# A change to a kernel

A Trainium2 kernel in raw Bass. Each change is traced through the code before it is run; then its result is given, and at the end why.

## The inputs

From the reference program:

~~~python
kernel_name = 'mk_gnn_resnorm_d4_gnn_r16_5ad15f'
~~~

The reference program's inputs, by name, type and shape:

~~~text
x: float32 [3125, 128]
src: int32 [103125]
dst: int32 [103125]
edge_weight: float32 [103125]
L0_gnn_Wq: float32 [128, 128]
L0_gnn_bq: float32 [128]
L0_gnn_Wk: float32 [128, 128]
L0_gnn_bk: float32 [128]
L0_gnn_Wv: float32 [128, 128]
L0_gnn_bv: float32 [128]
L0_gnn_Wo: float32 [128, 128]
L0_gnn_bo: float32 [128]
L0_gnn_ln1_g: float32 [128]
L0_gnn_ln1_b: float32 [128]
L0_gnn_W1: float32 [128, 512]
L0_gnn_b1: float32 [512]
L0_gnn_W2: float32 [512, 128]
L0_gnn_b2: float32 [128]
L0_gnn_ln2_g: float32 [128]
L0_gnn_ln2_b: float32 [128]
L1_gnn_W_self: float32 [2, 128, 128]
L1_gnn_b_self: float32 [2, 128]
L1_gnn_W_neigh: float32 [2, 128, 128]
L1_gnn_b_neigh: float32 [2, 128]
L1_gnn_layer_bias: float32 [2, 128]
L1_gnn_W_agg: float32 [128, 128]
L1_gnn_b_agg: float32 [128]
L2_gnn_W1l: float32 [128, 128]
L2_gnn_b1l: float32 [128]
L2_gnn_W1r: float32 [128, 128]
L2_gnn_b1r: float32 [128]
L2_gnn_a1: float32 [4, 32]
L2_gnn_c1: float32 [128]
L2_gnn_g1: float32 [128]
L2_gnn_be1: float32 [128]
L2_gnn_W2l: float32 [128, 128]
L2_gnn_b2l: float32 [128]
L2_gnn_W2r: float32 [128, 128]
L2_gnn_b2r: float32 [128]
L2_gnn_a2: float32 [4, 32]
L2_gnn_c2: float32 [128]
L2_gnn_g2: float32 [128]
L2_gnn_be2: float32 [128]
L2_gnn_W3l: float32 [128, 128]
L2_gnn_b3l: float32 [128]
L2_gnn_W3r: float32 [128, 128]
L2_gnn_b3r: float32 [128]
L2_gnn_a3: float32 [1, 128]
L2_gnn_c3: float32 [128]
L2_gnn_g3: float32 [128]
L2_gnn_be3: float32 [128]
L3_gnn_W: float32 [128, 128]
L3_gnn_b: float32 [128]
L3_gnn_gamma: float32 [128]
L3_gnn_beta: float32 [128]
~~~

## The kernel

This version passes the check below. Parts that the changes do not touch are left out, as marked.

~~~python
from contextlib import ExitStack
import concourse.bass as bass
import concourse.mybir as mybir
F32 = mybir.dt.float32
I32 = mybir.dt.int32
ALU = mybir.AluOpType
ACT = mybir.ActivationFunctionType
BF16 = mybir.dt.bfloat16
X_AXIS = mybir.AxisListType.X
P = 128
N_NODES = 3125
N_EDGES = 103125
D = 128
BLOCKS = -(-N_NODES // P)
GROUP = 4
WIDE = GROUP * D
GROUPS = -(-BLOCKS // GROUP)
LINE = D + 4
BLOCKS_PAD = GROUPS * GROUP
NODES_PAD = BLOCKS_PAD * P
# ... lines 21 to 27 left out
BODY_GROUPS = BODY // GROUP
# ... lines 29 to 52 left out
A_SLOTS = 6
A_BANK = 2
# ... lines 55 to 59 left out
A_LINE = 2 * P + A_DUMPS * 2 * WIN
# ... lines 61 to 71 left out
PORTION = 32
PORTIONS = STEPS // PORTION
PORTION_GROUPS = PORTION // GROUP
RESET_AT, FIRST_AT, LAST_AT, SAME_AT, FIRST01_AT = 0, P + 1, 2 * P + 1, 3 * P + 1, 4 * P + 1
# ... lines 76 to 81 stand in the diff
LOCALS = 8
FETCHED = 4
RING_PORTIONS = 3
assert STEPS % PORTION == 0 and PORTION_GROUPS == 8 and PORTIONS % RING_PORTIONS == 2
SLOPE = 0.2
LN_EPS = 1e-5
class Count:
    def __init__(self, sem):
        self.sem, self.base = sem, 0
    def at(self, n):
        return n + self.base
    def advance(self, n):
        self.base += n
class Builder:
    def __init__(self, nc, ctx, ins, out):
        self.nc, self.ctx, self.ins, self.out = nc, ctx, ins, out
        self.counts = {}
        self.names = 0
    def sb(self, ctx, name, shape, dt=F32, side="left"):
        self.names += 1
        return ctx.enter_context(self.nc.sbuf_tensor(f"{name}_{self.names}", shape, dt, side=side))
# ... lines 103 to 111 left out
    def bank(self, b):
        return self.ps[:, b * 512:(b + 1) * 512]
class Chain:
    def __init__(self, eng, count):
        self.eng, self.count, self.n = eng, count, 0
# ... lines 117 to 124 left out
def over_groups(t):
    return t.rearrange("p (k d) -> p k d", d=D)
HALVES = ((0, 4), (4, GROUPS))
class Sweeps:
    def __init__(self, B, *stages, orders={}, beside=None):
        halves = HALVES if len(stages) > 1 else ((0, GROUPS),)
        turns = [(s, h) for s in range(len(stages)) for h in range(len(halves))]
        def order_of(which):
            return [(step, g) for s, h in orders.get(which, turns) for step in stages[s] if step[1] == which for g in range(*halves[h])]
        self.beside = beside
        self.ordered = {e: order_of(e) for e in ("tensor", "vector", "scalar", "sync")}
        self.place = {(step[0], g): (e, i + 1) for e, order in self.ordered.items() for i, (step, g) in enumerate(order)}
        self.sems = {e: B.count("sweep_" + e) for e in self.ordered}
# ... lines 138 to 151 left out
    def done(self):
        for e, order in self.ordered.items():
            self.sems[e].advance(len(order) * (16 if e == "sync" else 1))
# ... lines 155 to 162 left out
class GroupSteps(Sweeps):
    def __init__(self, B, steps, pieces):
        super().__init__(B, steps)
        self.groups = pieces.groups
        for e in self.ordered:
            self.ordered[e] = [(step, g) for g in self.groups for step in steps if step[1] == e]
        self.place = {(step[0], g): (e, i + 1) for e, order in self.ordered.items() for i, (step, g) in enumerate(order)}
        first = steps[0][3]
        def when_summed(eng, g):
            eng.wait_ge(pieces.used.sem, pieces.used.at(PIECES * (self.groups.index(g) + 1)))
            return first(eng, g)
        for i, (step, g) in enumerate(self.ordered["vector"]):
            if step is steps[0]:
                self.ordered["vector"][i] = ((step[0], step[1], step[2], when_summed), g)
        self.of_group = {g: [at for at, (step, of) in enumerate(self.ordered["tensor"]) if of == g] for g in self.groups}
    def tensor(self, eng, n):
        place, piece = divmod(n, PIECES)
# ... lines 180 to 182 left out
        (name, e, after, emit), g = self.ordered["tensor"][at]
# ... lines 184 to 188 left out
        for at in self.of_group[self.groups[-1]]:
            self.one(eng, at)
class Loads:
    def __init__(self, B, pairs):
        self.pairs, self.landed = pairs, B.count("load_beside")
    def issue(self, eng):
        for dst, src in self.pairs:
            eng.dma_start(dst, src, allow_slow_non_contiguous=True).then_inc(self.landed.sem, 16)
# ... lines 197 to 200 left out
def grp(t, g, width=WIDE):
    return t[:, bass.ds(g * width, width)]
def store_step(name, table, lo, src, after):
    return (name, "sync", after, lambda eng, g: eng.dma_start(
        node_rows(table, lo, D)[:, g * GROUP:(g + 1) * GROUP, :], over_groups(grp(src, g))))
def lined(t):
    return t.rearrange("p (k c) -> p k c", c=LINE)
def row_of_nodes(row):
    return row[:, :].rearrange("p (o d) -> p o d", o=1).to_broadcast([P, GROUP, D])
def row_part(xl, g):
# ... lines 211 to 216 stand in the diff
            c = g * WIDE + k * D
            ins = eng.transpose(B.ps[:, c:c + D], src[:, c:c + D], B.ident[:, :])
        return ins
    def keep(eng, g):
        return eng.activation(grp(dst, g), grp(B.ps, g), ACT.Copy)
    return [(name + ".turn", "tensor", after, turn), (name, "scalar", [name + ".turn"], keep)]
def matmul_step(name, B, parts, after):
    def mm(eng, g):
        for k in range(GROUP):
            c = g * WIDE + k * D
# ... lines 227 to 231 left out
def add_row_step(name, dst, src, row, op, after):
    def f(eng, g):
        r = row[:, :].rearrange("p (o d) -> p o d", o=1).to_broadcast([P, GROUP, D])
        return eng.tensor_tensor(over_groups(grp(dst, g)), over_groups(grp(src, g)), r, op)
    return (name, "vector", after, f)
def add_step(name, dst, a, b, after, op=ALU.add):
# ... lines 238 to 248 left out
def layernorm_steps(B, name, dst, src, after, gamma=None, beta=None):
    st, mv, rs = B.ln_stats, B.ln_mean_var, B.ln_rstd
    def stats(eng, g):
# ... lines 252 to 260 left out
        return eng.activation(grp(rs, g, GROUP), var, ACT.Sqrt, bias=B.eps[:, 0:1])
# ... lines 262 to 283 left out
    steps = [(name + ".stats", "vector", after, stats),
# ... lines 285 to 293 left out
def load(B, pairs):
    landed = B.count("load")
    with B.nc.Block() as block:
        @block.sync
        def _(eng):
            for dst, src in pairs:
                eng.dma_start(dst, src, allow_slow_non_contiguous=True).then_inc(landed.sem, 16)
# ... lines 301 to 313 left out
class EdgeOrder:
    CHECKS = 3
    def __init__(self, B, ctx, tab, dst_f, step_f, ones):
        self.B, self.tab, self.dst_f, self.step_f, self.ones = B, tab, dst_f, step_f, ones
        self.keys = NODES_PAD // P
        self.counters = B.dram("counters", [NODES_PAD + P, 1])
        self.placed = {k: B.dram("placed_" + k, [EDGES_PER_ROW * P, 1], ap.dtype) for k, ap in tab.items()}
        self.ve, self.pe, self.follow_in = B.count("order_ve"), B.count("order_pe"), B.count("order_follow")
        self.follow = B.sb(ctx, "follow", [P, EDGES_PER_ROW], I32)
        self.falls = B.sb(ctx, "falls", [P, EDGES_PER_ROW])
        self.n_falls = B.sb(ctx, "n_falls", [P, 1])
        self.flag = B.sb(ctx, "flag", [P, 1], I32)
        self.before, self.after = B.sb(ctx, "before", [P, P]), B.sb(ctx, "after", [P, P])
        self.edge_p = B.sb(ctx, "edge_p", [P, 1])
        self.zero = B.sb(ctx, "zero_row", [P, self.keys + 1])
# ... lines 329 to 333 left out
    def compare(self, eng):
# ... lines 335 to 340 left out
        eng.tensor_reduce(self.n_falls[:, :], self.falls[:, :], X_AXIS, ALU.add).then_inc(self.ve.sem, 1)
# ... lines 342 to 352 left out
def sort_edges_if_needed(B, order):
    nc = B.nc
    tab, keys, counters, placed = order.tab, order.keys, order.counters, order.placed
    flag, before, after, edge_p, zero = order.flag, order.before, order.after, order.edge_p, order.zero
    token, wait_holder = B.count("sort_token").sem, B.count("sort_wait_holder").sem
    moved_in = [B.count(f"sort_moved{j}").sem for j in range(5)]
    with ExitStack() as ctx:
        row_i = B.sb(ctx, "row_i", [P, P], I32)
        row, same, part = (B.sb(ctx, n, [P, P]) for n in ("row", "same", "part"))
        col = {k: B.sb(ctx, "col_" + k, [P, 1], ap.dtype) for k, ap in tab.items()}
        key, count, rank, total, later, place = (
# ... lines 364 to 412 left out
        back = [dma_step(lambda c, k=k: (copy[k][:, :], placed[k].rearrange("(p j) o -> p (j o)", p=P))) for k in tab]
# ... lines 414 to 453 left out
class FirstQueries:
    def __init__(self, B, parts_ctx, ctx):
        w = {n: B.ins["L0_gnn_" + n] for n in ("Wq", "Wk", "Wv", "bq", "bk", "bv")}
        self.table = B.dram("kv", [NODES_PAD, 2 * D])
        self.q = q = B.sb(parts_ctx, "q", [P, GROUPS * WIDE], side="right")
        k_, v_, xt = (B.sb(ctx, n, [P, GROUPS * WIDE], side="right") for n in ("k", "v", "xt"))
        wt = {n: B.sb(ctx, n, [P, D], side="right") for n in w}
        self.loads = Loads(B, [(wt[n][:, :], w[n] if n[0] == "W" else rows_of(w[n], D)) for n in w])
        steps = transpose_steps(B, "xt", B.x, xt, [])
        before = "xt"
        for dst, c in ((q, "q"), (k_, "k"), (v_, "v")):
            steps.append(matmul_step(c + "mm", B, [(xt, wt["W" + c][:, :])], [before]))
            steps.append(add_row_step(c, dst, B.ps, wt["b" + c], ALU.add, [c + "mm"]))
            before = c
        steps += [store_step("store_k", self.table, 0, k_, ["k"]), store_step("store_v", self.table, D, v_, ["v"])]
        self.sweeps = Sweeps(B, steps)
# ... lines 470 to 472 left out
def lay_out_edges(B, queries):
    nc = B.nc
    ins = B.ins
# ... lines 476 to 479 left out
    B.keys = B.dram("keys", [L + 2, 1])
    keys = B.keys.tensor
    flat = {"src": ins["src"], "dst": ins["dst"], "w": ins["edge_weight"]}
    with ExitStack() as ctx:
# ... lines 484 to 508 left out
        gat = B.count("edge_gather")
# ... lines 510 to 514 left out
        order = EdgeOrder(B, order_ctx, tab, dst_f, step_f, ones)
# ... lines 516 to 617 left out
        with nc.Block() as block:
            @block.gpsimd
            def _(eng):
                n = 0
                for k in rows:
                    for c in range(STEP_COLS):
                        eng.indirect_dma_start(rows[k][:, c, :], None, tab[k][:, :],
                                               bass.IndirectOffsetOnAxis(ap=chunk_i[:, c:c + 1], axis=0)
                                               ).then_inc(gat.sem, 16)
                        n += 1
                eng.dma_start(block_of_step.rearrange("(c p) -> p c", p=P), block_f[:, :],
                              allow_slow_non_contiguous=True).then_inc(gat.sem, 16)
                n += 1
                eng.wait_ge(gat.sem, gat.at(16 * n))
# ... lines 632 to 637 left out
        B.tab = tab
# ... lines 639 to 655 left out
                eng.tensor_copy(src_f[:, :, :], rows["src"][:, :, :])
# ... lines 657 to 690 left out
def field(value, shift, values, most, unit=1):
    over = value // (1 << shift) if shift else value
    return (over % values).with_bounds(min_val=0, max_val=most) * unit
class BlockRegisters:
    def __init__(self, B, eng, groups):
        self.B, self.eng = B, eng
        self.regs = [eng.alloc_register(f"block{B.fresh()}") for q in range(groups)]
# ... lines 698 to 702 left out
        return self.eng.snap(self.regs[at], min_val=0, max_val=(1 << 30) - 1)
# ... lines 704 to 708 left out
def gather_rows(B, eng, slots, table, width, s, sems):
# ... lines 710 to 715 left out
class AdjacencySteps:
    def __init__(self, B, ctx):
        self.lo, self.at, self.w = (B.sb(ctx, n, [P, A_PAD]) for n in ("adj_lo", "adj_at", "adj_w"))
        self.iota = B.sb(ctx, "adj_iota", [P, SPAN])
        u16 = mybir.dt.uint16
        self.pe_table = B.sb(ctx, "adj_pe_table", [1, A_STEPS], mybir.dt.uint8)
        self.evac_table = B.sb(ctx, "adj_evac_table", [1, A_STEPS // 2], u16)
        self.end_table = B.sb(ctx, "adj_end_table", [1, BLOCKS], u16)
# ... lines 724 to 748 left out
        at, lo, dst = (B.sb(ctx, n, [P, A_COLS, P]) for n in ("a_at", "a_lo", "a_dst"))
# ... lines 750 to 889 left out
                eng.tensor_scalar(lo_i[:, :, :], rows["src"][:, :, :], P - 1, None, ALU.bitwise_and)
                link(eng.tensor_scalar(hi_i[:, :, :], rows["src"][:, :, :], 7, None, ALU.arith_shift_right))
# ... lines 892 to 929 left out
def dot_scores_and_adjacency(B, A, table, heads, queries, logits, loads):
# ... lines 931 to 933 left out
    with ExitStack() as ctx:
# ... lines 935 to 940 left out
        at = B.sb(ctx, "at_hot", [P, A_HOTS, A_GROUP, SPAN])
# ... lines 942 to 946 left out
        hots, weighed, summed, copied, room, stored = (
# ... lines 948 to 954 left out
        with nc.Block() as block:
# ... lines 956 to 966 left out
            def _(eng):
                eng.sem_inc(room.sem, 2)
                loads.issue(eng)
                end = eng.alloc_register(f"end{B.fresh()}")
                lines = stage[:, :].rearrange("p (h l) -> p h l", l=A_LINE)
                with eng.Fori(0, BLOCKS) as b:
                    eng.load(end, A.end_table[0:1, bass.ds(b, 1)])
                    eng.wait_ge(copied.sem, eng.snap(end, min_val=1, max_val=A_STEPS // 2) + copied.at(A_SLOTS))
                    eng.dma_start(B.adj[bass.ds(b * P, P), :].rearrange("p (h d) -> p h d", d=P),
                                  lines[:, :, bass.ds((b % 2) * P, P)]).then_inc(stored.sem, 16)
# ... lines 977 to 983 left out
            def _(eng):
# ... lines 985 to 998 left out
                def keep(n, q):
                    eng.dma_start(over_groups(B.spool[bass.ds(n * P, P), :]), group_rows(q, D)).then_inc(kept[q].sem, 16)
# ... lines 1001 to 1040 left out
            def _(eng):
                eng.sem_inc(zed.sem, RING_GROUPS * 2)
                def make_adjacency_hots(n, slot):
# ... lines 1044 to 1052 left out
                    ins.then_inc(weighed.sem, 1)
                for n in range(2):
                    make_adjacency_hots(n, n)
                with eng.Fori(0, RING_TURNS) as i:
                    for q in range(RING_GROUPS):
# ... lines 1058 to 1066 left out
                        eng.tensor_reduce(logits[:, bass.ds(n * (GROUP * heads), GROUP * heads)],
                                          zz.rearrange("p (m d) -> p m d", d=dim), X_AXIS, ALU.add).then_inc(zed.sem, 1)
            @block.tensor
            def _(eng):
# ... lines 1071 to 1077 left out
                with eng.Fori(0, RING_TURNS) as i:
                    for q in range(RING_GROUPS):
# ... lines 1080 to 1093 left out
                        eng.wait_ge(weighed.sem, weighed.at(1) + n)
                        for k in range(A_GROUP):
                            j = (q % 2) * A_GROUP + k
                            if k % 2 == 0:
                                eng.wait_ge(copied.sem, copied.at(2 + k // 2) + n * A_PAIRS)
                                after = field(slots[j // 4], 8 * (j % 4) + 4, 8, A_SLOTS - 1, 512) + A_BANK * 512
# ... lines 1100 to 1140 left out
PIECES = BLOCKS // HI_PIECE
RING = 4
LAST_FIRST = [GROUPS - 1] + list(range(GROUPS - 1))
class AdjacencyPieces:
    def __init__(self, B, ctx, side="left", groups=range(GROUPS)):
        self.B, self.groups = B, list(groups)
        self.tile = B.sb(ctx, "piece", [P, RING, GROUP, HI_PIECE, P], side=side)
        self.loaded = [B.count(f"piece{r}") for r in range(RING)]
        self.used = B.count("piece_used")
        self.order = [(g, c) for g in self.groups for c in range(PIECES)]
# ... lines 1151 to 1161 left out
def adjacency_pass(B, x, pieces, beside=None, then=None):
# ... lines 1163 to 1195 left out
    for r in range(RING):
        loaded[r].advance(16 * len(range(r, len(pieces.order), RING)))
    used.advance(len(pieces.order))
    if then:
        then.done()
class BesideFirstPass:
    TURN_AFTER, LAST_TURN_AFTER, COUNT_AFTER = 0, 3, 8
    LINKS = 33
# ... lines 1204 to 1210 stand in the diff
            B.count("portion_" + n) for n in ("ve", "pe", "dma", "stored", "turn", "copied", "summed"))
        self.flags = B.dram("portion_flags", [2, STEPS_PAD])
        keys = STEP_COLS * (P + 2)
        self.kr = gat.xl[:, 0:keys].rearrange("p (c k) -> p c k", c=STEP_COLS)
        self.ones, self.upper = (gat.xl[:, keys + j * P:keys + (j + 1) * P] for j in range(2))
        self.masks = gat.sums[:, 0:STEP_COLS * MASK_WIDE].rearrange("p (c w) -> p c w", c=STEP_COLS)
        self.flag = B.sb(ctx, "flag01", [P, 2, STEP_COLS])
        self.flag_row = B.sb(ctx, "flag_row", [PORTIONS, 2, PORTION])
        self.both = B.sb(ctx, "both", [PORTIONS, PORTION])
        self.rows = gat.xl[0:PORTIONS, keys + 2 * P:keys + 2 * P + ROW_WIDE]
        self.zero = B.sb(ctx, "p_zero", [P, BLOCKS])
        self.first = B.sb(ctx, "first_local", [1, PORTIONS])
        self.tot, self.end, self.lane, self.step = (B.sb(ctx, "node_" + n, [P, BLOCKS]) for n in ("tot", "end", "lane", "step"))
        self.end_i, self.part_i = (B.sb(ctx, "node_" + n, [P, BLOCKS], I32) for n in ("end_i", "part_i"))
    def bank(self, lo, n):
        return self.B.ps[:, self.BANK * 512 + lo:self.BANK * 512 + lo + n]
    def tensor(self, eng, n):
        B = self.B
# ... lines 1229 to 1242 left out
        B, ve, dma, stored = self.B, self.ve, self.dma, self.stored
# ... lines 1244 to 1266 left out
    def vector(self, eng):
        B, ve, dma, pe = self.B, self.ve, self.dma, self.pe
        kr, masks, flag, rows, both = self.kr, self.masks, self.flag, self.rows, self.both
        tot, end, end_i, part_i = self.tot, self.end, self.end_i, self.part_i
# ... lines 1271 to 1310 left out
        go, through = self.flag_row[:, 0, :], self.flag_row[:, 1, :]
        each_head = both[:, :].rearrange("p (o s) -> p o s", o=1).to_broadcast([PORTIONS, MOST_HEADS, PORTION])
        def heads_at(at):
            return rows[:, at:at + MOST_HEADS * OPEN].rearrange("p (h s) -> p h s", h=MOST_HEADS)
# ... lines 1315 to 1320 left out
        link(eng.tensor_scalar(rows[:, GO_BWD_AT:GO_BWD_AT + PORTION - 1], go[:, 1:PORTION], -1.0, BIG, ALU.add, ALU.mult))
        link(eng.memset(both[:, PORTION - 1:PORTION], 0.0))
        link(eng.tensor_tensor(both[:, 0:PORTION - 1], go[:, 1:PORTION], through[:, 0:PORTION - 1], ALU.mult))
# ... lines 1324 to 1334 stand in the diff
        self.ve.advance(self.LINKS)
        self.pe.advance(1)
        self.dma.advance(16 * (STEP_COLS + 1))
# ... lines 1338 to 1342 left out
def gat_pass(B, table, heads, att, xt, xl, own, w_r, b_r, make_end):
# ... lines 1344 to 1347 left out
    HOTS, MIXES = 4, 4
    OPS, TURNED, KEPT, SCORED = 24, 6, 5, 2 * PORTION_GROUPS + 1
    BEHIND = PORTION_GROUPS + PORTION_GROUPS // 2
    ASKED_FOR = STEP_GROUPS + 3
    with ExitStack() as ctx:
# ... lines 1353 to 1358 left out
        hot = B.sb(ctx, "vhot", [P, MIXES, WIDE])
# ... lines 1360 to 1377 left out
        asked_index, hot_made, asked, zed, reduced = (
            B.count("gat_" + n) for n in ("index", "hot", "asked", "zed", "reduced"))
        soft, turned, kept, stored = (B.count("gat_" + n) for n in ("soft", "turned", "kept", "stored"))
# ... lines 1381 to 1387 stand in the diff
            return g * NODE_OPS + k
        def run_portions(eng, emit):
            with eng.Fori(0, 1):
# ... lines 1391 to 1419 left out
        with nc.Block() as block:
            @block.gpsimd
            def _(eng):
# ... lines 1423 to 1435 left out
                for b in range(BLOCKS):
# ... lines 1437 to 1439 left out
                    eng.indirect_dma_start(B.got[:, b, :, :].rearrange("p j h -> p (j h)"), None, B.maxima,
                                           bass.IndirectOffsetOnAxis(ap=B.node_at[:, b:b + 1], axis=0)).then_inc(picked[b >= HALVES[1][0] * GROUP].sem, 16)
# ... lines 1442 to 1481 left out
            def _(eng):
                def ask(p, slot):
                    eng.activation(index[:, slot, :], B.edge_src[:, bass.ds(p * PORTION, PORTION)], ACT.Copy).then_inc(asked_index.sem, 1)
                def make_hot(v, m):
# ... lines 1486 to 1491 left out
                    eng.activation(hot[:, v % MIXES, :], hot[:, v % MIXES, :], ACT.Relu, bias=B.part[:, 2:3], scale=-4.0).then_inc(hot_v.sem, 1)
# ... lines 1493 to 1536 left out
                eng.activation(B.sums[:, GROUPS * WIDE:(GROUPS + 1) * WIDE], B.ps[:, last:last + WIDE], ACT.Copy).then_inc(moved.sem, 1)
# ... lines 1538 to 1541 left out
            def _(eng):
# ... lines 1543 to 1560 left out
                def portion(p, slot, turn, scored, weighed):
# ... lines 1562 to 1629 left out
                    def weigh(v, m, of):
                        eng.wait_ge(used.sem, used.at(1) + m)
                        weights = in_portion(alpha[:, :], v).rearrange("p s (h o) -> p s h o", o=1)
# ... lines 1633 to 1640 left out
                    for q in range(PORTION_GROUPS):
                        n = p * PORTION_GROUPS + q
                        zz = z[:, q % 2, :]
                        if scored:
# ... lines 1645 to 1647 left out
                            eng.tensor_tensor(over_groups(zz), over_groups(B.bank(ASK_BANK + q % 2)), lined(rows[:, slot, q, :])[:, :, 0:D], ALU.add).then_inc(zed.sem, 1)
# ... lines 1649 to 1656 left out
                        if scored:
                            eng.wait_ge(reduced.sem, reduced.at(2 * q + 1) + p * SCORED)
                            eng.tensor_reduce(in_portion(lg[:, slot, 0:R], q), zz.rearrange("p (k h d) -> p k h d", k=GROUP, h=heads),
                                              X_AXIS, ALU.add).then_inc(reduced.sem, 1)
# ... lines 1661 to 1667 left out
                        if summed(p, q, 1):
                            back = 1 if q + 1 >= BEHIND - PORTION_GROUPS else 2
# ... lines 1670 to 1676 left out
                def node_targets():
# ... lines 1678 to 1682 left out
                    row = b_r[:, :].rearrange("p (o d) -> p o d", o=1).to_broadcast([P, GROUP, D])
# ... lines 1684 to 1829 left out
class LastWeights:
    LINKS = 11
    def __init__(self, B, ctx, heads, own):
        self.B, self.heads, self.own = B, heads, own
        self.we, self.ws, self.top, self.tot, self.new = (
            B.sb(ctx, n, [P, BLOCKS_PAD * heads]) for n in ("we", "ws", "top", "tot", "new"))
        self.none = B.sb(ctx, "none", [P, BLOCKS_PAD])
        self.picked = [B.count(f"gat_picked{half}") for half in range(2)]
        self.small, self.exps = B.count("gat_small"), B.count("gat_exps")
# ... lines 1839 to 1846 left out
    def vector(self, eng):
        B, heads, own = self.B, self.heads, self.own
# ... lines 1849 to 1870 left out
    def done(self):
        for half, blocks in enumerate((HALVES[0][1] * GROUP, BLOCKS - HALVES[1][0] * GROUP)):
            self.picked[half].advance(16 * blocks)
        self.small.advance(self.LINKS)
# ... lines 1875 to 1883 stand in the diff
        self.none, self.shift = (scratch[:, 5 * n + j * BLOCKS_PAD:5 * n + (j + 1) * BLOCKS_PAD] for j in range(2))
        self.picked = [B.count(f"gat_picked{half}") for half in range(2)]
        self.small, self.exps, self.vec, self.root, self.normed, self.turned, self.kept, self.made, self.stored = (
# ... lines 1887 to 1901 stand in the diff
    def scalar(self, eng):
        B, wt, h, heads, place = self.B, self.wt, self.h, self.heads, self.place
        for half, (a, b) in enumerate(HALVES):
# ... lines 1905 to 1907 left out
        for half, (a, b) in enumerate(HALVES):
            eng.wait_ge(self.vec.sem, self.vec.at(place["aggr", b - 1]))
            var = B.ln_mean_var[:, a * GROUP * 2:b * GROUP * 2].rearrange("p (k c) -> p k c", c=2)[:, :, 1]
            eng.activation(B.ln_rstd[:, a * GROUP:b * GROUP], var, ACT.Sqrt, bias=B.eps[:, 0:1]).then_inc(self.root.sem, 1)
            eng.wait_ge(self.vec.sem, self.vec.at(place["shift", a]))
# ... lines 1913 to 1923 left out
        eng.activation(grp(self.h, g), self.B.bank(g), ACT.Relu, scale=self.wt["g_col"][:, 0:1], bias=self.wt["be_col"][:, 0:1]
                       ).then_inc(self.kept.sem, 1)
    def vector(self, eng):
        B, wt, following, heads, own, xl, h = self.B, self.wt, self.following, self.heads, self.own, self.xl, self.h
        w, top, tot, new, none, picked = self.w, self.top, self.tot, self.new, self.none, self.picked
        small, exps, vec, made, place, order, SMALL = (
# ... lines 1930 to 1939 left out
        def did(ins, key):
            emitted.append(key)
            ins.then_inc(vec.sem, 1)
        def wait_for(key, g):
            eng.wait_ge(vec.sem, vec.at(place[key, g]))
        def smalls(half, lo, hi):
# ... lines 1946 to 1961 left out
            link(eng.tensor_tensor(w[:, :, at], w[:, :, at], tot[:, at].rearrange("p (o n) -> p o n", o=1).to_broadcast(
                [P, 2, (hi - lo) * heads]), ALU.mult))
            assert n[0] == SMALL * (half + 1)
        def weigh(dst, j, g):
            m = GROUP * heads
# ... lines 1967 to 1975 stand in the diff
            for g in range(a, b):
                lines = row_part(xl, g).rearrange("p k (h d) -> p k h d", h=heads)
                own_weight = grp(w[:, 1, :], g, GROUP * heads).rearrange("p (k h o) -> p k h o", k=GROUP, o=1)
                did(eng.tensor_tensor(lines, lines, own_weight.to_broadcast([P, GROUP, heads, dim]), ALU.mult), ("s", g))
            for g in range(a, b):
                wait_for("s", g)
# ... lines 1982 to 1991 stand in the diff
            for g in range(a, b):
                wait_for("stats", g)
                for k in range(GROUP):
                    ins = eng.bn_aggr(B.ln_mean_var[:, bass.ds((g * GROUP + k) * 2, 2)], B.ln_stats[:, bass.ds((g * GROUP + k) * 6, 6)])
                did(ins, ("aggr", g))
        def norms(a, b):
# ... lines 1998 to 2000 left out
            did(eng.reciprocal(rs, rs), ("inv", a))
            wait_for("inv", a)
            mean = B.ln_mean_var[:, a * GROUP * 2:b * GROUP * 2].rearrange("p (k c) -> p k c", c=2)[:, :, 0]
# ... lines 2004 to 2024 stand in the diff
        smalls(1, c * GROUP, d * GROUP)
        norms(a, b)
        sums(c, d)
        norms(c, d)
        bias_and_linear_part()
        assert emitted == order
    def tensor(self, eng):
        B, h = self.B, self.h
        def turn(g):
            eng.wait_ge(self.normed.sem, self.normed.at(g + 1))
            for k in range(GROUP):
                c = g * WIDE + k * D
                ins = eng.transpose(B.ps[:, c:c + D], h[:, c:c + D], B.ident[:, :])
            ins.then_inc(self.turned.sem, 1)
        def make(g):
# ... lines 2040 to 2047 stand in the diff
                make(g - 1)
        make(GROUPS - 1)
    def done(self):
        for half, blocks in enumerate((HALVES[0][1] * GROUP, BLOCKS - HALVES[1][0] * GROUP)):
            self.picked[half].advance(16 * blocks)
        self.small.advance(self.SMALL * len(HALVES))
        for c in (self.exps, self.root):
            c.advance(len(HALVES))
        self.vec.advance(len(self.order))
# ... lines 2057 to 2059 left out
def segment_softmax(B, heads, scale, logits, extra):
# ... lines 2061 to 2069 left out
    with ExitStack() as ctx:
# ... lines 2071 to 2076 left out
        row = B.sb(ctx, "row", [1, 4 * R + 1])
# ... lines 2078 to 2092 left out
        with nc.Block() as block:
# ... lines 2094 to 2099 left out
            def _(eng):
                eng.wait_ge(early.sem, early.at(16 * EARLY))
                eng.tensor_tensor(reset[:, 0:split], key[:, 1:split + 1], key[:, 0:split], ALU.subtract).then_inc(apart.sem, 1)
# ... lines 2103 to 2149 left out
            def _(eng):
# ... lines 2151 to 2196 left out
                for j in range(n_batch):
# ... lines 2198 to 2201 left out
                    eng.tensor_tensor(lg[:, t, :, :], lg[:, t, :, :], top, ALU.subtract).then_inc(ve.sem, 1)
# ... lines 2203 to 2209 left out
def value_pass(B, heads, extra, extra_width):
    nc = B.nc
    dim = D // heads
    with ExitStack() as ctx:
        vals = B.sb(ctx, "vals", [P, BODY_GROUPS, WIDE])
        hot = B.sb(ctx, "vhot", [P, BODY_GROUPS, GROUP, P])
# ... lines 2216 to 2227 left out
        with nc.Block() as block:
# ... lines 2229 to 2236 left out
            def _(eng):
                eng.wait_ge(blank.sem, blank.at(1))
                with eng.Fori(0, TURNS) as i:
                    for q in range(BODY_GROUPS):
# ... lines 2241 to 2244 left out
                        eng.activation(hot_b[:, q, :, :], hot[:, q, :, :], ACT.Copy).then_inc(halved.sem, 1)
# ... lines 2246 to 2260 left out
            def _(eng):
# ... lines 2262 to 2264 left out
                with eng.Fori(0, TURNS) as i:
                    for q in range(BODY_GROUPS):
                        n = i * BODY_GROUPS + q
                        eng.wait_ge(used.sem, used.at(1) + n)
                        one_hot(B, eng, hot[:, q, :, :], n * GROUP).then_inc(hot_made.sem, 1)
# ... lines 2270 to 2306 left out
    sums = B.extra_sums[:, 0:BLOCKS, :]
# ... lines 2308 to 2326 left out
def attention_layer(B, queries, parts_ctx, allocate):
    w = {k: B.ins["L0_gnn_" + k] for k in ("Wo", "bo", "ln1_g", "ln1_b",
                                          "W1", "b1", "W2", "b2", "ln2_g", "ln2_b")}
    heads, hidden = 8, 4
    with ExitStack() as ctx:
# ... lines 2332 to 2337 left out
        vec = {n: B.sb(ctx, n, [P, D]) for n in ("bo", "b2", "ln1_g", "ln1_b", "ln2_g", "ln2_b")}
# ... lines 2339 to 2361 left out
        agg, tr = tiles[0:2]
        h1 = tiles[2:6]
        xt, inv_row, scratch = tiles[4], tiles[5], tiles[3]
# ... lines 2365 to 2377 left out
        before = "ht"
# ... lines 2379 to 2392 left out
        def fetch(eng):
# ... lines 2394 to 2397 left out
            eng.dma_start(B.maxima.rearrange("(l s) c -> l (s c)", s=STEPS).rearrange("l (j n) -> l j n", n=width),
                          zeros.to_broadcast([P, PORTIONS, width])).then_inc(cleared.sem, 16)
# ... lines 2400 to 2408 left out
        orders = {"tensor": [(OUT, 0), (OUT, 1), (TURNED, 0), (INNER, 0), (TURNED, 1), (INNER, 1), (SECOND, 0), (SECOND, 1)],
                  "scalar": [(OUT, 0), (OUT, 1), (FIRST, 0), (TURNED, 0), (FIRST, 1), (INNER, 0), (TURNED, 1), (INNER, 1),
                             (SECOND, 0), (SECOND, 1)]}
        node_sweeps(B, out, first, turned, inner, second, orders=orders, beside=fetch)
        loads.done()
def gcn_layers(B, tiles, weights, gat, table):
    ins = B.ins
    agg, tr, h, _, trx, inv_row = tiles
    raw, wt, bias, b_out, pieces = weights.raw, weights.turned, weights.bias, weights.b_out, weights.pieces
# ... lines 2418 to 2422 left out
    def means(l):
        return [add_step("sum", agg, B.ps, trx, []),
                add_step("mean", tr, agg, inv_row, ["sum"], ALU.mult),
                matmul_step("mm", B, [(trx, wt[f"self{l}"][:, :]), (tr, wt[f"neigh{l}"][:, :])], ["mean"])]
    def features(l):
        return [add_row_step("pre", agg, B.ps, bias[l][0], ALU.add, ["mm"]), leaky_step("h", h, agg, ["pre"])]
    node_sweeps(B, means(0), features(0) + transpose_steps(B, "xt", h, trx, ["h"]), beside=pieces.fetch_first)
    adjacency_pass(B, h, pieces)
    end = [add_row_step("o", agg, B.ps, b_out, ALU.add, ["mm2"]),
           add_step("res", B.x, B.x, agg, ["o"])]
    end += layernorm_steps(B, "x", B.x, B.x, ["res"])
    end += transpose_steps(B, "gt", B.x, gat.h, ["x"])
    end += [matmul_step("lmm", B, [(gat.h, gat.weights[1]["Wl"][:, :])], ["gt"]),
            ("l", "vector", ["lmm"], lambda eng, g: eng.tensor_tensor(
                row_part(gat.xl, g), over_groups(grp(B.ps, g)), row_of_nodes(gat.weights[1]["bl"]), ALU.add)),
            ("l.a", "vector", ["l"], lambda eng, g: eng.tensor_tensor(
                over_groups(grp(agg, g)), row_part(gat.xl, g), row_of_nodes(gat.weights[1]["lin"]), ALU.mult)),
            ("l.sum", "vector", ["l.a"], lambda eng, g: eng.tensor_reduce(
                linear_part(gat.xl, g, 4), grp(agg, g).rearrange("p (k h d) -> p k h d", k=GROUP, h=4), X_AXIS, ALU.add)),
            ("store", "sync", ["l.sum"], lambda eng, g: eng.dma_start(
                node_rows(table, 0, LINE)[:, g * GROUP:(g + 1) * GROUP, :], lined(grp(gat.xl, g, GROUP * LINE))))]
    node_sweeps(B, means(1), features(1) + transpose_steps(B, "ht", h, tr, ["h"])
                + [matmul_step("mm2", B, [(tr, wt["out"][:, :])], ["ht"])], end)
class GcnWeights:
    def __init__(self, B, ctx):
        ins = B.ins
        self.raw = {k: B.sb(ctx, k, [P, D], side="right") for k in ("self0", "self1", "neigh0", "neigh1", "out")}
        self.turned = {k: B.sb(ctx, k + "_t", [P, D], side="right") for k in self.raw}
        self.bias = {l: [B.sb(ctx, f"bias{l}{j}", [P, D], side="right") for j in range(3)] for l in range(2)}
        self.b_out = B.sb(ctx, "b_out", [P, D], side="right")
        self.pieces = AdjacencyPieces(B, ctx, "right")
        self.pairs = [(self.raw[f"{n}{l}"][:, :], ins[f"L1_gnn_W_{n}"][l]) for n in ("self", "neigh") for l in range(2)]
        self.pairs += [(self.raw["out"][:, :], ins["L1_gnn_W_agg"]), (self.b_out[:, :], rows_of(ins["L1_gnn_b_agg"], D))]
        self.pairs += [(self.bias[l][j][:, :], rows_of(ins["L1_gnn_" + n][l], D))
                       for l in range(2) for j, n in enumerate(("b_self", "b_neigh", "layer_bias"))]
class GatTiles:
    def __init__(self, B, ctx):
        self.xl = B.sb(ctx, "xl", [P, BLOCKS_PAD * LINE])
        self.sums = B.sb(ctx, "moved_sums", [P, max((GROUPS + 1) * WIDE, STEP_COLS * MASK_WIDE)])
        B.sums = self.sums[:, 0:(GROUPS + 1) * WIDE]
        self.h = self.sums[:, WIDE:(GROUPS + 1) * WIDE]
        self.weights = {layer: {n: B.sb(ctx, f"gat{layer}_{n}", [P, D]) for n in ("Wl", "Wr", "bl", "br", "a", "c", "g", "be")}
                        for layer in (1, 2, 3)}
        self.pairs = []
        for layer, wt in self.weights.items():
            for n, tile in wt.items():
                w = B.ins[f"L2_gnn_{n[0]}{layer}{n[1:]}" if n in ("Wl", "Wr", "bl", "br") else f"L2_gnn_{n}{layer}"]
# ... lines 2470 to 2475 stand in the diff
                wt[n + "_col"] = B.sb(ctx, f"gat{layer}_{n}_col", [P, 1])
# ... lines 2477 to 2489 stand in the diff
            we, ws = weighed.we, weighed.ws
            last.allocate()
            loads = Loads(B, last.pairs)
            def fetch(eng):
# ... lines 2494 to 2502 left out
            steps = node_row_steps(B, "root_row", last.root_row, last.tr, last.ones, B.root_degree, [])
            steps += [scale_heads_step("e", h, h, we, heads, []),
                      ("s", "vector", [], lambda eng, g: eng.tensor_tensor(
# ... lines 2506 to 2514 stand in the diff
            end += transpose_steps(B, "t", B.x, last.tr, ["x", "root_row"])
            end += [("a", "scalar", ["x"], scaled)]
            node_sweeps(B, steps, end, beside=fetch)
            loads.done()
class LastLayer:
    def __init__(self, B, ctx):
        self.B, self.ctx = B, ctx
    def allocate(self):
        B, ctx = self.B, self.ctx
        self.a, self.tr, self.root_row = (B.sb(ctx, n, [P, GROUPS * WIDE], side="right") for n in ("na", "ntr", "root_row"))
        self.wt = {n: B.sb(ctx, "n_" + n, [P, D], side="right") for n in ("W", "b", "gamma", "beta")}
# ... lines 2526 to 2535 left out
def normalised_gcn_layer(B, last, a):
    tr, wt = last.tr, last.wt
# ... lines 2538 to 2543 left out
    steps = [add_step("s", a, B.ps, last.root_row, [], ALU.mult),
# ... lines 2545 to 2548 left out
    end = layernorm_steps(B, "ln", a, a, ["gelu"], wt["gamma"], wt["beta"])
# ... lines 2550 to 2552 left out
    adjacency_pass(B, last.a, last.pieces, then=GroupSteps(B, steps + gelu + end, last.pieces))
def build(nc, ins, out):
    with ExitStack() as ctx:
        B = Builder(nc, ctx, ins, out)
        B.ps = ctx.enter_context(nc.psum_tensor("sums", [P, 8 * 512], F32))
        B.x = B.sb(ctx, "x", [P, GROUPS * WIDE])
        B.ident = B.sb(ctx, "ident", [P, P])
        B.zeros = B.sb(ctx, "zeros", [P, 512], mybir.dt.bfloat16)
        B.iota = B.sb(ctx, "iota", [P, P])
        B.eps = B.sb(ctx, "eps", [P, 1])
        B.part = B.sb(ctx, "part", [P, 3])
        B.edge_src, B.edge_local = (B.sb(ctx, n, [P, STEPS_PAD]) for n in ("edge_src", "edge_local"))
        B.first_hot = B.sb(ctx, "first_hot", [P, 2, PORTIONS])
        B.node_at = B.sb(ctx, "node_at", [P, BLOCKS], I32)
        B.maxima_needed = B.sb(ctx, "maxima_needed", [P, BLOCKS], I32)
        B.has_edges = B.sb(ctx, "has_edges", [P, BLOCKS])
        B.got = B.sb(ctx, "got", [P, BLOCKS, 2, 4])
        B.index_ring = B.sb(ctx, "index_ring", [P, RING_STEPS], I32)
        B.blocks = B.sb(ctx, "blocks", [1, STEPS_PAD], mybir.dt.uint8)
        B.ln_stats = B.sb(ctx, "ln_stats", [P, BLOCKS_PAD * 6])
        B.ln_mean_var = B.sb(ctx, "ln_mean_var", [P, BLOCKS_PAD * 2])
        B.ln_rstd = B.sb(ctx, "ln_rstd", [P, BLOCKS_PAD])
        B.degree, B.degree_1, B.inv_degree, B.root_degree = (
            B.sb(ctx, n, [P, BLOCKS_PAD]) for n in ("degree", "degree_1", "inv_degree", "root_degree"))
        B.extra_sums = B.sb(ctx, "extra_sums", [P, BLOCKS_PAD, EXTRA])
        B.spool = B.dram("spool", [STEP_GROUPS * P, WIDE])
        B.local_rows = B.dram("local_rows", [STEPS_PAD * P], BF16)
        B.adj = B.dram("adj", [BLOCKS * P, A_WIDE])
        B.masks = B.dram("masks", [STEPS, MASK_WIDE])
        B.row_masks = B.dram("row_masks", [PORTIONS, ROW_WIDE])
        B.maxima = B.dram("maxima", [P * STEPS, 8])
        table = B.dram("gat", [NODES_PAD, LINE])
# ... lines 2585 to 2588 left out
        with ExitStack() as gat_ctx:
            with ExitStack() as node_ctx:
# ... lines 2591 to 2596 left out
                gat = GatTiles(B, gat_ctx)
# ... lines 2598 to 2615 left out
~~~

## The check

Each version is built for the chip and then run in the instruction-level simulator with its race detector on. The run must end, and the outputs must be finite and agree with the reference within bounds. A version can fail by a data race, a semaphore race, a deadlock, NaN or inf, wrong values, a read of memory that it has not written, or a refusal by the build. The simulator fills memory that was never written with NaN and refuses most reads of bytes that still belong to an earlier tile.

## Change 1, to the kernel above

~~~diff
--- before.py
+++ after.py
@@ -76,6 +76,7 @@
 MASK_WIDE = 5 * P + 1
 OPEN = PORTION + 1
 MOST_HEADS = 4
+GAT_HEADS = ((1, 4), (2, 4), (3, 1))
 FWD_AT, BWD_AT, SUM_AT, GO_FWD_AT = (j * MOST_HEADS * OPEN for j in range(4))
 GO_BWD_AT, GO_SUM_AT = GO_FWD_AT + PORTION, GO_FWD_AT + 2 * PORTION
 ROW_WIDE = GO_FWD_AT + 3 * PORTION
@@ -211,6 +212,13 @@
     return lined(grp(xl, g, GROUP * LINE))[:, :, 0:D]
 def linear_part(xl, g, heads):
     return lined(grp(xl, g, GROUP * LINE))[:, :, D:D + heads]
+def linear_sums(B, a, b, heads):
+    return B.bank(GROUPS)[:, a * GROUP * MOST_HEADS:b * GROUP * MOST_HEADS].rearrange("p (k h) -> p k h", h=MOST_HEADS)[:, :, 0:heads]
+def linear_matmuls(B, eng, x, g, lin_w, heads):
+    for k in range(GROUP):
+        at = (g * GROUP + k) * MOST_HEADS
+        ins = eng.matmul(B.bank(GROUPS)[:, at:at + heads], x[:, g * WIDE + k * D:g * WIDE + (k + 1) * D], lin_w[:, 0:heads], start=True, stop=True)
+    return ins
 def transpose_steps(B, name, src, dst, after):
     def turn(eng, g):
         for k in range(GROUP):
@@ -1204,7 +1212,7 @@
     BANK = 7
     def __init__(self, B, ctx, gat, turned, biases):
         loads = Loads(B, gat.pairs)
-        self.rows_of_layers = [(wt["a"], wt["lin"]) for wt in gat.weights.values()]
+        self.layers = [(gat.weights[layer], heads) for layer, heads in GAT_HEADS]
         self.B, self.turned, self.biases, self.loads = B, turned, biases, loads
         assert len(turned) == 5 and len(biases) == 4
         self.ve, self.pe, self.dma, self.stored, self.turn, self.copied, self.summed = (
@@ -1324,11 +1332,16 @@
         link(eng.tensor_scalar(heads_at(BWD_AT)[:, :, 0:PORTION - 1], each_head[:, :, 0:PORTION - 1], -1.0, BIG, ALU.add, ALU.mult))
         link(eng.tensor_copy(self.zero[:, 0:1], self.zero[:, 1:2]))
         self.loads.wait(eng)
-        for a, lin in self.rows_of_layers:
-            ins = eng.tensor_scalar(lin[:, :], a[:, :], SLOPE, None, ALU.mult)
+        eng.tensor_scalar(self.layers[0][0]["lin"][:, :], self.layers[0][0]["a"][:, :], SLOPE, None, ALU.mult)
+        for wt, heads in self.layers[1:]:
+            ins = eng.scalar_tensor_tensor(out=wt["lin"][:, :], in0=wt["a"][:, :], scalar=SLOPE, in1=wt["Wl"][:, :], op0=ALU.mult, op1=ALU.mult)
         link(ins)
-        for a, lin in self.rows_of_layers:
-            ins = eng.tensor_scalar(a[:, :], a[:, :], 1.0 - SLOPE, None, ALU.mult)
+        for wt, heads in self.layers[1:]:
+            ins = eng.tensor_reduce(wt["lin_w"][:, 0:heads], wt["lin"][:, :].rearrange("p (h d) -> p h d", h=heads), X_AXIS, ALU.add)
+        for wt, heads in self.layers:
+            eng.tensor_scalar(wt["a"][:, :], wt["a"][:, :], 1.0 - SLOPE, None, ALU.mult)
+            eng.tensor_tensor(wt["bl"][:, :], wt["bl"][:, :], wt["c"][:, :], ALU.add)
+            ins = eng.tensor_tensor(wt["br"][:, :], wt["br"][:, :], wt["c"][:, :], ALU.subtract)
         link(ins)
         assert link.n == self.LINKS
     def done(self):
@@ -1381,7 +1394,7 @@
         hot_v, mixed, used, moved, blank = (B.count("gat_" + n) for n in ("hot_v", "mixed", "used", "moved", "blank"))
         wait_holder, whole = B.count("wait_holder"), B.count("maxima_whole")
         picked = [B.count(f"gat_picked{half}") for half in range(2)]
-        end = make_end(z[:, :, :].rearrange("p s w -> p (s w)"), hot)
+        end = make_end(z[:, :, :].rearrange("p s w -> p (s w)"))
         targets, of_nodes = (B.count("gat_" + n) for n in ("targets", "of_nodes"))
         NODE_OPS = 5
         def node_op(g, k):
@@ -1875,9 +1888,9 @@
         self.exps.advance(1)
 class NextTable:
     SMALL = 9
-    def __init__(self, B, scratch, products, wt, following, heads, own, next_heads, xl, h, table):
+    def __init__(self, B, scratch, wt, following, heads, own, next_heads, xl, h, table):
         self.B, self.wt, self.following, self.heads, self.own, self.xl, self.h, self.table = B, wt, following, heads, own, xl, h, table
-        self.products, self.next_heads = products, next_heads
+        self.next_heads = next_heads
         n = BLOCKS_PAD * heads
         self.w = scratch[:, 0:2 * n].rearrange("p (j n) -> p j n", j=2)
         self.top, self.tot, self.new = (scratch[:, (2 + j) * n:(3 + j) * n] for j in range(3))
@@ -1887,15 +1900,15 @@
             B.count("gat_" + n) for n in ("small", "exps", "vec", "root", "normed", "flip", "flipped", "made", "table"))
         order = []
         for a, b in HALVES:
-            order += [(n, g) for n in ("e", "s", "sum", "c", "stats", "aggr") for g in range(a, b)]
+            order += [(n, g) for n in ("e", "s", "sum", "stats", "aggr") for g in range(a, b)]
             order += [("inv", a), ("shift", a)]
-        for g in range(GROUPS + 2):
-            order += [(n, g - back) for back, n in ((0, "xl"), (1, "product"), (2, "lin")) if 0 <= g - back < GROUPS]
+        for a, b in HALVES:
+            order += [("xl", g) for g in range(a, b)] + [("lin", a)]
         self.order = order
         self.place = {key: i + 1 for i, key in enumerate(order)}
     def sync(self, eng):
         for g in range(GROUPS):
-            eng.wait_ge(self.vec.sem, self.vec.at(self.place["lin", g]))
+            eng.wait_ge(self.vec.sem, self.vec.at(self.place["lin", max(a for a, b in HALVES if a <= g)]))
             eng.dma_start(node_rows(self.table, 0, LINE)[:, g * GROUP:(g + 1) * GROUP, :], lined(grp(self.xl, g, GROUP * LINE))
                           ).then_inc(self.stored.sem, 16)
         eng.wait_ge(self.stored.sem, self.stored.at(16 * GROUPS))
@@ -1967,9 +1980,6 @@
             f = grp(w[:, j, :], g, m).rearrange("p (m o) -> p m o", o=1).to_broadcast([P, m, dim])
             rows = grp(dst, g).rearrange("p (m d) -> p m d", m=m)
             return eng.tensor_tensor(rows, rows, f, ALU.mult)
-        def add_row(g, src, row):
-            r = row[:, :].rearrange("p (o d) -> p o d", o=1).to_broadcast([P, GROUP, D])
-            return over_groups(src), r
         def sums(a, b):
             for g in range(a, b):
                 did(weigh(h, 0, g), ("e", g))
@@ -1982,10 +1992,6 @@
                 did(eng.tensor_tensor(over_groups(grp(h, g)), over_groups(grp(h, g)), row_part(xl, g), ALU.add), ("sum", g))
             for g in range(a, b):
                 wait_for("sum", g)
-                src, row = add_row(g, grp(h, g), wt["c"])
-                did(eng.tensor_tensor(src, src, row, ALU.add), ("c", g))
-            for g in range(a, b):
-                wait_for("c", g)
                 for k in range(GROUP):
                     ins = eng.bn_stats(B.ln_stats[:, bass.ds((g * GROUP + k) * 6, 6)], h[:, bass.ds(g * WIDE + k * D, D)])
                 did(ins, ("stats", g))
@@ -2004,21 +2010,13 @@
             did(eng.scalar_tensor_tensor(out=self.shift[:, blocks], in0=mean, scalar=-1.0, in1=rs, op0=ALU.mult, op1=ALU.mult),
                 ("shift", a))
         def bias_and_linear_part():
-            after = 1 if self.next_heads == 1 else GROUP
-            for g in range(GROUPS + 2):
-                if g < GROUPS:
+            after = self.next_heads
+            for a, b in HALVES:
+                for g in range(a, b):
                     eng.wait_ge(made.sem, made.at(g + 1))
                     did(eng.tensor_tensor(row_part(xl, g), over_groups(B.bank(g)), row_of_nodes(following["bl"]), ALU.add), ("xl", g))
-                if 0 <= g - 1 < GROUPS:
-                    wait_for("xl", g - 1)
-                    if g - 1 >= GROUP:
-                        wait_for("lin", g - 1 - GROUP)
-                    did(eng.tensor_tensor(over_groups(self.products[:, (g - 1) % GROUP, :]), row_part(xl, g - 1),
-                                          row_of_nodes(following["lin"]), ALU.mult), ("product", g - 1))
-                if 0 <= g - 2:
-                    wait_for("product", g - 2)
-                    did(eng.tensor_reduce(linear_part(xl, g - 2, after), self.products[:, (g - 2) % GROUP, :].rearrange(
-                        "p (k h d) -> p k h d", k=GROUP, h=after), X_AXIS, ALU.add), ("lin", g - 2))
+                lines = lined(xl[:, a * GROUP * LINE:b * GROUP * LINE])[:, :, D:D + after]
+                did(eng.tensor_copy(lines, linear_sums(B, a, b, after)), ("lin", a))
         (a, b), (c, d) = HALVES
         smalls(0, a * GROUP, b * GROUP)
         sums(a, b)
@@ -2040,8 +2038,10 @@
             eng.wait_ge(self.kept.sem, self.kept.at(g + 1))
             for k in range(GROUP):
                 c = g * WIDE + k * D
-                ins = eng.matmul(B.ps[:, c:c + D], h[:, c:c + D], self.following["Wl"][:, :], start=True, stop=True)
-            ins.then_inc(self.made.sem, 1)
+                eng.matmul(B.ps[:, c:c + D], h[:, c:c + D], self.following["Wl"][:, :], start=True, stop=True)
+            if g == HALVES[1][0]:
+                eng.wait_ge(self.vec.sem, self.vec.at(self.place["lin", 0]))
+            linear_matmuls(B, eng, h, g, self.following["lin_w"], self.next_heads).then_inc(self.made.sem, 1)
         for g in range(GROUPS):
             turn(g)
             if g:
@@ -2470,6 +2470,7 @@
                 self.pairs.append((tile[:, :], w if n in ("Wl", "Wr") else rows_of(w, D)))
         for wt in self.weights.values():
             wt["lin"] = B.sb(ctx, "gat_lin", [P, D])
+            wt["lin_w"] = B.sb(ctx, "gat_lin_w", [P, MOST_HEADS])
         for layer in (1, 2):
             wt = self.weights[layer]
             for n in ("g", "be"):
@@ -2477,13 +2478,13 @@
             self.pairs += [(wt[n + "_col"][:, :], B.ins[f"L2_gnn_{n}{layer}"].rearrange("(c p) -> p c", p=P)) for n in ("g", "be")]
 def gatv2_layers(B, gat, table, last):
     xl, h, weights = gat.xl, gat.h, gat.weights
-    for layer, heads in ((1, 4), (2, 4), (3, 1)):
+    for layer, heads in GAT_HEADS:
         wt = weights[layer]
         with ExitStack() as lctx:
             own = B.sb(lctx, "own", [P, BLOCKS_PAD * heads])
             weighed = LastWeights(B, lctx, heads, own) if layer == 3 else None
-            def make_end(scratch, products):
-                return weighed or NextTable(B, scratch, products, wt, weights[layer + 1], heads, own, 4 if layer == 1 else 1, xl, h, table)
+            def make_end(scratch):
+                return weighed or NextTable(B, scratch, wt, weights[layer + 1], heads, own, 4 if layer == 1 else 1, xl, h, table)
             gat_pass(B, table, heads, wt["a"], h, xl, own, wt["Wr"], wt["br"], make_end)
             if layer < 3:
                 continue
@@ -2506,9 +2507,8 @@
                           row_part(xl, g), row_part(xl, g),
                           grp(ws, g, GROUP).rearrange("p (k o) -> p k o", o=1).to_broadcast([P, GROUP, D]), ALU.mult)),
                       ("sum", "vector", ["e", "s"], lambda eng, g: eng.tensor_tensor(
-                          over_groups(grp(h, g)), over_groups(grp(h, g)), row_part(xl, g), ALU.add)),
-                      add_row_step("c", h, h, wt["c"], ALU.add, ["sum"])]
-            steps += layernorm_steps(B, "ln", h, h, ["c"], wt["g"], wt["be"])
+                          over_groups(grp(h, g)), over_groups(grp(h, g)), row_part(xl, g), ALU.add))]
+            steps += layernorm_steps(B, "ln", h, h, ["sum"], wt["g"], wt["be"])
             steps += [("h", "scalar", ["ln"], lambda eng, g: eng.activation(grp(h, g), grp(h, g), ACT.Relu))]
             end = [add_step("res", B.x, B.x, h, ["h"])]
             end += layernorm_steps(B, "x", B.x, B.x, ["res"])
~~~

### Trace

1. Hunks in order.
- `GAT_HEADS` constant: layers 1, 2 and 3 with 4, 4 and 1 heads.
- `linear_sums` and `linear_matmuls`: new PSUM use of `B.bank(GROUPS)`, 4 columns per block.
- `BesideFirstPass.__init__`: `self.layers` replaces `rows_of_layers`.
- `BesideFirstPass.vector`: `lin` changes for layers 2 and 3, `lin_w` is new, `bl += c`, `br -= c`.
- `gat_pass` and `NextTable.__init__`: `products` goes.
- `order` and `sync`: key "c" goes, "product" goes, "lin" becomes one entry per half.
- `sums`: the bias-row add goes.
- `bias_and_linear_part`: a PSUM copy per half replaces multiply and reduce.
- `make`: extra matmuls, a wait on `vec`, and `made` moved to the last extra matmul.
- `GatTiles`: three `[P, 4]` tiles.
- `gatv2_layers`: loop and `make_end` signature, and the last layer's "c" step goes.

2. Arithmetic of the bias fold. Does adding `c` to `bl` reproduce the removed add? The table becomes h·Wl + bl + c. The layer result is `h * w0` plus `xl * own_weight`, and `w` was multiplied by the inverse total `tot`. The weights, own edge included, sum to one, so `c` appears once. Scores use xl + targets, and targets take `br - c`, so c cancels inside the nonlinearity. Layer 1's table is made in `gcn_layers` with `gat.weights[1]["bl"]`, after the first pass, so it holds the folded bias too. All three layers lose their own "c" add and all three have folded rows.

3. Arithmetic of the linear part. Old: sum over d of SLOPE·a_d·xl_d. New for layers 2 and 3: h·(sum over d of SLOPE·a_d·Wl[:, d]), without the bl term. The missing term is one constant per head for every source, own edge included, and softmax drops it. For layer 1 the term with c is likewise constant. The `lin` of layer 1 is still SLOPE·a, which `l.a` in `gcn_layers` reads. No other printed line reads `lin` of layers 2 and 3. `a` is multiplied by 1 − SLOPE only after the link, so `lin` sees the unscaled row.

4. `BesideFirstPass` ordering. `lin` (layers 2 and 3) is written, then `link(ins)`, then `tensor_reduce` reads it. The Trainium skill says a same-engine read after write on VectorE needs a semaphore. Does link wait? Its body is left out, but the lines around it read the `both` result right after a link, so it is a chained wait. The layer 1 op has no link of its own, but the FIFO places it before the linked op. In the second group, `a`, `bl` and `br` of each layer are disjoint and none is read again before the last link. The number of links here is two before and two after, so `assert link.n == self.LINKS` keeps 33. `Wl` and `c` come through `gat.pairs`, and `self.loads.wait(eng)` stands before.

5. Operand legality. `scalar_tensor_tensor` has two SBUF inputs, both full tiles from partition 0, so there is no quadrant mismatch. The reduce has input [128, 4, 32] and output [128, 4] for layer 2, and [128, 1, 128] to [128, 1] for layer 3. Columns 1:4 of layer 3's `lin_w` stay unwritten, and the matmul reads `lin_w[:, 0:1]` only.

6. Matmul shapes. Stationary is `h` features × 128 nodes, moving is `lin_w` features × heads, output nodes × heads. Both partitions are the input feature, as with `Wl`. GROUPS = 7, so the bank is 7, columns 3584 to 4095. For g = 0, k = 0 the column is 0; g = 3, k = 3 gives 60; g = 6, k = 3 gives 108 to 111, inside 512. Each has `start=True`; the Trainium skill (PSUM) says this clears bits over the bank but leaves data, and nothing accumulates here, so earlier columns survive.

7. Is bank 7 still in use when g = 0 writes it? The portions' last move is the scalar `activation(B.sums[:, GROUPS * WIDE...], B.ps[:, last:...])`. `make(0)` waits `kept.at(1)`, an increment on a scalar activation from the end stage, which follows that move on the FIFO of ScalarE. The ask banks are read by VectorE in the portions, before any `vec` increment; `turn(0)` waits `normed`, which follows `vec`. The exact bank constants are left out, but every bank-7 reader of the portions lies behind one of these two.

8. Vector read of bank 7 against tensor writes. First half: `xl` for g = 0..3 waits made 1..4, then ("lin", 0) reads columns 0:64. The tensor's next bank-7 write is in `make(4)`, with `if g == HALVES[1][0]` (4) waiting `vec.at(place["lin", 0])`. `turn(4)` and `turn(5)` touch banks 4 and 5 only. ("lin", 4) follows made 7, after the last matmul, and reads columns 64:112. No overlap on the bank remains.

9. `made` moved. The bank g matmuls carry no increment, but the increment sits on a later matmul. The tensor page states that MATMULs complete in program order, so `made.at(g + 1)` covers bank g too. Does vector meet `make(1)` in bank 7 while reading bank 0? It reads a different bank, so no.

10. Can the new wait close a cycle? Tensor at `make(4)` has done turns 0..5 and makes 0..3. Vector needs made 1..4 for ("lin", 0), all posted. Both halves' norms are emitted before `bias_and_linear_part`, and normed 5 and 6 depend on shift(4), already behind. Scalar must supply kept 1..4; those depend on turned, done. Scalar's printed waits name aggr and shift, never lin. The tensor then goes on to turn(6) and make(5). No cycle.

11. Place counts. Emission per half is e, s, sum, stats, aggr, then inv, shift; half one follows whole. Then xl 0..3, lin 0, xl 4..6, lin 4. `order` lists the same keys: half 0 has 4·5 + 2 = 22 entries, half 1 has 3·5 + 2 = 17, and xl 0 is number 40, lin 0 is 44, lin 4 is 48. `done` advances by `len(self.order)`, 48. The stats still wait `("sum", g)`, so the removed "c" wait leaves no open read.

12. `sync`. g = 0..3 waits lin 0, g = 4..6 waits lin 4. By 44, xl 0..3 and their linear columns are written. Vector meanwhile writes groups 4..6, other bytes. For next_heads = 1 the copy is [128, 16, 1] into column D; columns D+1:D+4 keep finite values of the previous layer. For 4 heads the copy is [128, 16, 4] on both sides; half two has 12 blocks on both. One PSUM input, fp32 to SBUF, is legal for VectorE.

13. Names and space. `make_end(z...)` takes one argument, matching the definition, and `self.products` has no printed reader left. The three new tiles are 16 bytes of payload per partition each, so the growth is small.

14. Weighing. No fault was met. The riskiest new access is the vector's read of bank 7 beside the tensor's second-half writes there; it is closed by `eng.wait_ge(self.vec.sem, self.vec.at(self.place["lin", 0]))`. Some risk stays in left-out lines that might use bank 7 or the old names. The forecast is a pass.

Verdict before the run: it passes the check (chance of passing: 86 in 100).

### Result

The version passed the check. It also gave the right result on a Trainium2 chip.

## Why change 1 passed

A near version failed with a data race:

~~~text
PsumBankConflict: PSUM bank conflict (core 0): DVE READ(sums) and the earlier PE WRITE(sums) both use PSUM bank 7, partitions 0-31, and nothing orders them: the earlier instruction is PE instruction #5726 and engine DVE is only synchronized with PE instructions through #5716.
Prior Instruction I-8196 :  PE Matmult out=[dt.float32@sums_set+3636:[[4096, 128], [1, 4]]] in=[dt.float32@gat_lin_w_261_set:[[4, 128], [1, 4]], dt.float32@moved_sums_235_set+2176:[[4487, 128], [1, 128]]] start_tensor_calc=True stop_tensor_calc=True tile_size=(128, 128) tile_position=(0, 0) 
[cut]
~~~

From that version to this one (the hunks that bear on the fault; one other is left out):

~~~diff
--- before.py
+++ after.py
@@ -213,6 +213,6 @@
 def linear_part(xl, g, heads):
     return lined(grp(xl, g, GROUP * LINE))[:, :, D:D + heads]
-def linear_sums(B, g, heads):
-    return B.bank(GROUPS)[:, g * GROUP * MOST_HEADS:(g + 1) * GROUP * MOST_HEADS].rearrange("p (k h) -> p k h", k=GROUP)[:, :, 0:heads]
+def linear_sums(B, a, b, heads):
+    return B.bank(GROUPS)[:, a * GROUP * MOST_HEADS:b * GROUP * MOST_HEADS].rearrange("p (k h) -> p k h", h=MOST_HEADS)[:, :, 0:heads]
 def linear_matmuls(B, eng, x, g, lin_w, heads):
     for k in range(GROUP):
@@ -1901,10 +1903,11 @@
             order += [(n, g) for n in ("e", "s", "sum", "stats", "aggr") for g in range(a, b)]
             order += [("inv", a), ("shift", a)]
-        order += [(n, g) for g in range(GROUPS) for n in ("xl", "lin")]
+        for a, b in HALVES:
+            order += [("xl", g) for g in range(a, b)] + [("lin", a)]
         self.order = order
         self.place = {key: i + 1 for i, key in enumerate(order)}
     def sync(self, eng):
         for g in range(GROUPS):
-            eng.wait_ge(self.vec.sem, self.vec.at(self.place["lin", g]))
+            eng.wait_ge(self.vec.sem, self.vec.at(self.place["lin", max(a for a, b in HALVES if a <= g)]))
             eng.dma_start(node_rows(self.table, 0, LINE)[:, g * GROUP:(g + 1) * GROUP, :], lined(grp(self.xl, g, GROUP * LINE))
                           ).then_inc(self.stored.sem, 16)
@@ -2009,8 +2012,10 @@
         def bias_and_linear_part():
             after = self.next_heads
-            for g in range(GROUPS):
-                eng.wait_ge(made.sem, made.at(g + 1))
-                did(eng.tensor_tensor(row_part(xl, g), over_groups(B.bank(g)), row_of_nodes(following["bl"]), ALU.add), ("xl", g))
-                did(eng.tensor_copy(linear_part(xl, g, after), linear_sums(B, g, after)), ("lin", g))
+            for a, b in HALVES:
+                for g in range(a, b):
+                    eng.wait_ge(made.sem, made.at(g + 1))
+                    did(eng.tensor_tensor(row_part(xl, g), over_groups(B.bank(g)), row_of_nodes(following["bl"]), ALU.add), ("xl", g))
+                lines = lined(xl[:, a * GROUP * LINE:b * GROUP * LINE])[:, :, D:D + after]
+                did(eng.tensor_copy(lines, linear_sums(B, a, b, after)), ("lin", a))
         (a, b), (c, d) = HALVES
         smalls(0, a * GROUP, b * GROUP)
@@ -2035,4 +2040,6 @@
                 c = g * WIDE + k * D
                 eng.matmul(B.ps[:, c:c + D], h[:, c:c + D], self.following["Wl"][:, :], start=True, stop=True)
+            if g == HALVES[1][0]:
+                eng.wait_ge(self.vec.sem, self.vec.at(self.place["lin", 0]))
             linear_matmuls(B, eng, h, g, self.following["lin_w"], self.next_heads).then_inc(self.made.sem, 1)
         for g in range(GROUPS):
@@ -2429,6 +2436,8 @@
             ("l", "vector", ["lmm"], lambda eng, g: eng.tensor_tensor(
                 row_part(gat.xl, g), over_groups(grp(B.ps, g)), row_of_nodes(gat.weights[1]["bl"]), ALU.add)),
-            ("l.mm", "tensor", ["gt"], lambda eng, g: linear_matmuls(B, eng, gat.h, g, gat.weights[1]["lin_w"], 4)),
-            ("l.sum", "vector", ["l.mm", "l"], lambda eng, g: eng.tensor_copy(linear_part(gat.xl, g, 4), linear_sums(B, g, 4))),
+            ("l.a", "vector", ["l"], lambda eng, g: eng.tensor_tensor(
+                over_groups(grp(agg, g)), row_part(gat.xl, g), row_of_nodes(gat.weights[1]["lin"]), ALU.mult)),
+            ("l.sum", "vector", ["l.a"], lambda eng, g: eng.tensor_reduce(
+                linear_part(gat.xl, g, 4), grp(agg, g).rearrange("p (k h d) -> p k h d", k=GROUP, h=4), X_AXIS, ALU.add)),
             ("store", "sync", ["l.sum"], lambda eng, g: eng.dma_start(
                 node_rows(table, 0, LINE)[:, g * GROUP:(g + 1) * GROUP, :], lined(grp(gat.xl, g, GROUP * LINE))))]
~~~

The risk is `B.bank(GROUPS)`, bank 7: all groups' linear sums share it, so a VectorE read of one group can meet a TensorE write of the next. The PSUM page forbids two engines in one bank and quadrant at once, even at other columns.

In `NextTable`, `("lin", 0)` reads columns 0:64 after `made` 4. `make(4)` holds its bank-7 matmuls behind `eng.wait_ge(self.vec.sem, self.vec.at(self.place["lin", 0]))`. The second read follows `made` 7, after the last matmul. The other `xl` reads are in banks 0 to 6.

The near version read bank 7 per group, with nothing holding the next group's matmuls. Its message names a PE write at `sums` offset 3636 = 3584 + 52, which is group 3, k = 1. Counting `sb` names from `moved_sums_235`, 24 weight tiles and one `lin` follow, so `gat_lin_w_261` is layer 1's. The write is therefore `"l.mm"` in `gcn_layers`, and the DVE read is likely an earlier group's `"l.sum"`. The passing version keeps layer 1 on `"l.a"` and a VectorE reduce, so bank 7 is not used there. The per-group read in `NextTable` had the same missing order; that it would also be reported is likely, not run.

The trace in hindsight. The forecast was right. Step 8 decided it, with step 10 ruling out a cycle. Recounted: `xl` 0 is place 40, `("lin", 0)` 44, `("lin", 4)` 48, and the columns end at 111. Step 4 inferred the wait inside `link`, and step 7 rested on left-out bank constants and portion reads; the pass supports both on this schedule. Step 3's dropping of a constant from every score also rests partly on the left-out own-edge code, and the matching values support it.

To carry over. When several groups' small matmul results are packed into one PSUM bank, check that each VectorE read is ordered against the later groups' writes to that bank as well as the write it consumes; disjoint columns do not help.
